# A change to a kernel

A Trainium2 kernel in raw Bass. Each change is traced through the code before it is run; then its result is given, and at the end why.

## The inputs

From the reference program:

~~~python
kernel_name = 'mk_vit_tower_d2_tok_img768_r4_87f92d'
~~~

The reference program's inputs, by name, type and shape:

~~~text
x: float32 [32, 96, 96, 3]
L0_tok_W_proj: float32 [768, 192]
L0_tok_b_proj: float32 [192]
L0_tok_cls_token: float32 [1, 1, 192]
L0_tok_pos_embedding: float32 [37, 192]
L0_attn_basis_w: float32 [64, 192]
L0_attn_core: float32 [64, 64]
L0_attn_head_residual: float32 [12, 64, 64]
L0_attn_value_w: float32 [192, 192]
L0_attn_value_b: float32 [192]
L0_ffn_w1: float32 [192, 96]
L0_ffn_b1: float32 [96]
L0_ffn_w2: float32 [96, 8]
L0_ffn_b2: float32 [8]
L0_ffn_down_w: float32 [8, 192, 256]
L0_ffn_down_b: float32 [8, 256]
L0_ffn_up_w: float32 [8, 256, 192]
L0_ffn_gamma: float32 [192]
L0_ffn_beta: float32 [192]
L1_attn_w_qkv: float32 [192, 768]
L1_attn_temp: float32 [12, 1]
L1_attn_w_out: float32 [768, 192]
L1_attn_b_out: float32 [192]
L1_ffn_router_w: float32 [192, 8]
L1_ffn_w_gate: float32 [8, 192, 192]
L1_ffn_w_up: float32 [8, 192, 192]
L1_ffn_w_down: float32 [8, 192, 192]
L1_ffn_ws_gate: float32 [192, 768]
L1_ffn_ws_up: float32 [192, 768]
L1_ffn_ws_down: float32 [768, 192]
L1_ffn_sg_w: float32 [192, 1]
L1_ffn_sg_b: float32 [1]
~~~

## The kernel

This version passes the check below. Parts that the changes do not touch are left out, as marked.

~~~python
from contextlib import ExitStack
import concourse.bass as bass
from concourse import mybir
F32 = mybir.dt.float32
F32R = mybir.dt.float32r
U32 = mybir.dt.uint32
ALU = mybir.AluOpType
ACT = mybir.ActivationFunctionType
X = mybir.AxisListType.X
D = 192
DR = D - 128
NI, NTOK = 32, 37
# ... lines 13 to 16 left out
KP = 6
# ... lines 18 to 64 left out
    def at(self, c, k):
        assert c * self.per + k > 0, self.name
        return c * self.per + k
# ... lines 68 to 84 left out
def body(nc, a, ctx):
# ... lines 86 to 94 left out
    pack = sb("pack", [128, K_ALL])
# ... lines 96 to 135 left out
    x_high = [room.take("patches_high%d" % n, [128, KP * NT], F32R) for n in range(3)]
# ... lines 137 to 156 left out
    x_raw, x_low = [[t[i][:, t[2]:t[2] + KP * NT] for t in x_at] for i in (0, 1)]
# ... lines 158 to 167 left out
    def plain(eng):
        eng.sem_inc(wait_taken, 1)
# ... lines 170 to 173 left out
    def n_early(c):
        return (0, 1, 3, 5)[c]
# ... lines 176 to 191 left out
    def norm_moments(dve, n):
        for p in range(NP):
            dve.wait_ge(PREP["st"].sem, PREP["st"].at(n, p + 1))
            plain(dve)
# ... lines 196 to 226 left out
    def turned_dve(dve, n, u, bank):
        dve.wait_ge(PREP["xh"].sem, PREP["xh"].at(n, 1))
        dve.tensor_tensor(parts(u)[1], banks[:, bank, 0:NT], parts(u)[0].bitcast(F32),
                          ALU.subtract).then_inc(PREP["xl"].sem, 1)
# ... lines 231 to 233 left out
    def rest_dve(dve, n, u, bank):
        r = parts(u)[2]
        dve.wait_ge(PREP["rh"].sem, PREP["rh"].at(n, 1))
        dve.tensor_tensor(r[64:128], banks[64:128, bank, 0:NT], r[64:128].bitcast(F32),
                          ALU.subtract).then_inc(PREP["rl"].sem, 1)
# ... lines 239 to 241 left out
    MISC, GB = 7, 6
    def gates_dve(dve, S, c, part, first_layer, bank=MISC):
# ... lines 244 to 248 left out
        def step(ins, wait=True):
# ... lines 250 to 255 left out
        if part == 0:
# ... lines 257 to 265 left out
            plain(dve)
# ... lines 267 to 269 left out
            dve.tensor_tensor(ex, lg, w8(tp[:, :, 0:1]), ALU.subtract).then_inc(S["gs"].sem, 1)
# ... lines 271 to 291 left out
    def gates_act(act, S, c, first_layer):
        act.wait_ge(S["gs"].sem, S["gs"].at(c, 1))
        if not first_layer:
            act.activation(rt[:, 7, :, 4:5], rt[:, 7, :, 4:5], ACT.Exp).then_inc(S["ga"].sem, 1)
            act.wait_ge(S["ga"].sem, S["ga"].at(c, 1))
        act.activation(rt[:, 1, :, 0:8], rt[:, 1, :, 0:8], ACT.Exp).then_inc(S["ge"].sem, 1)
    def gates_pe(pe, S, c, bank=MISC, gx=gx):
        pe.wait_ge(S["gx"].sem, S["gx"].at(c, S["gx"].per))
        plain(pe)
# ... lines 301 to 303 left out
    def gates_out(dve, S, c, w, bank=MISC):
# ... lines 305 to 316 left out
    M0 = new_mix("ffn0", 20, 1)
# ... lines 318 to 327 left out
    def router_act(act, n, bank=MISC):
        act.wait_ge(r1_done.sem, r1_done.at(n, 1))
        act.activation(g1[:], banks[0:96, bank, 0:NT], ACT.Gelu, bias=pack[0:96, K_B1:K_B1 + 1]).then_inc(r1_act.sem, 1)
    def logits_pe(pe, n, bank=MISC):
# ... lines 332 to 335 left out
        mm.then_inc(M0["lg"].sem, 1)
    setup, const_in = sem("setup_vec"), sem("const_in")
    x_in = [sem("patches%d_in" % n) for n in range(NC)]
    x_hi, x_lo, x_lo0 = sem("patches_high"), sem("patches_low"), sem("first_patches_low")
# ... lines 340 to 344 left out
    tok_done, h0_done = sig("tok_done", 2), sig("tok_added", 2)
# ... lines 346 to 361 left out
    T_BANK, L_BANK, V_BANK, MISC0 = 5, 7, 6, 4
# ... lines 363 to 367 left out
    def repeat(eng, n, k):
        t, s = ((xa[0], "xh"), (xa[1], "xl"), (xa[2], "rl"))[k]
        v = t[:].bitcast(F32).rearrange("q (i n) -> q i n", i=IMG).unsqueeze(2).to_broadcast([128, IMG, GH, NTOK])
        eng.wait_ge(PREP[s].sem, PREP[s].at(n_early(n), 1))
        if k == 2:
            eng.wait_ge(PREP["rh"].sem, PREP["rh"].at(n_early(n), 1))
# ... lines 374 to 391 left out
    def latents_dve(dve, n):
        dve.wait_ge(lat_ev.sem, lat_ev.at(n, 1))
        dve.tensor_tensor(ls[64:128], banks[64:128, L_BANK, 0:NT], ls[64:128].bitcast(F32),
                          ALU.subtract).then_inc(lat_low.sem, 1)
# ... lines 396 to 405 left out
    def less_max_dve(dve, n, p):
        S = banks[0:RT, S_BANK[p % 2], 0:NH * NTOK].rearrange("q (h m) -> q h m", h=NH)
# ... lines 408 to 412 left out
        dve.tensor_tensor(sx[:, p].rearrange("q (h m) -> q h m", h=NH), S,
                          sm[:, p, 0].unsqueeze(2).to_broadcast([RT, NH, NTOK]), ALU.subtract).then_inc(sub_done.sem, 1)
    def exps_act(act, n):
        act.wait_ge(sub_done.sem, sub_done.at(n, NP))
        for p in range(NP):
            act.activation(sx[:, p], sx[:, p], ACT.Exp).then_inc(e_done.sem, 1)
# ... lines 419 to 424 left out
    def probs_act(act, n, p):
        act.wait_ge(pt_done.sem, pt_done.at(n, p + 1))
        if p >= 2:
            act.wait_ge(c_done.sem, c_done.at(n, p - 1))
        elif n:
            act.wait_ge(c_done.sem, c_done.at(n - 1, p + 3))
        own = pts[:, p % 2].rearrange("q g i t -> q g (i t)").rearrange("q g (a n) -> q g a n", n=NTOK)
        turned = banks[0:VR, L_BANK, 0:NT].rearrange("q (i a s n) -> q i (a s) n", i=2, a=2, s=2)
        act.activation(own[:, :, 0:4:3, :], turned.rearrange("q i g n -> q g i n"), ACT.Copy).then_inc(pt_ev.sem, 1)
# ... lines 434 to 436 left out
        rec = sm[:, p, 1]
        dve.wait_ge(c_done.sem, c_done.at(n, p + 1))
        dve.reciprocal(rec, ctx_out[:, :, HD]).then_inc(rec_done.sem, 1)
        dve.wait_ge(rec_done.sem, rec_done.at(n, p + 1))
        dve.tensor_tensor(normed.rearrange("q (h d) -> q h d", h=NH), ctx_out[:, :, 0:HD],
                          rec.unsqueeze(2).to_broadcast([RT, NH, HD]), ALU.mult).then_inc(c_n.sem, 1)
        dve.wait_ge(c_n.sem, c_n.at(n, p + 1))
        dve.wait_ge(vb_done.sem, vb_done.at(n, 1))
        dve.tensor_tensor(h1(n * NP + p), h1(n * NP + p), normed, ALU.add).then_inc(c_h.sem, 1)
    def value_bias_pool(pool, n):
        pool.wait_ge(PREP["xn"].sem, PREP["xn"].at(n_early(n), NP))
        pool.tensor_tensor(hc(n * NP), hc(n * NP), row["vb"].unsqueeze(1).to_broadcast([RT, NP, D]),
                           ALU.add).then_inc(vb_done.sem, 1)
    def latents_pe(pe, n):
        turned_wait(pe, n_early(n))
        b = [w[:, o:o + 128] for o in (0, 128) for w in (w0h, w0l)]
        if n:
            pe.wait_ge(pt_ev.sem, pt_ev.at(n - 1, NP))
        split_pass(pe, banks[:, L_BANK, 0:NT], b, (xa[0][:], xa[1][:], xa[2][:])).then_inc(lat_done.sem, 1)
    def u_pe(pe, n, j):
        m = slice(128 * j, 128 * j + 128)
        if j == 0:
            pe.wait_ge(lat_low.sem, lat_low.at(n, 1))
        if j == 1:
            pe.wait_ge(lat_ev.sem, lat_ev.at(n, 3))
        if j >= 2:
            s = u_ev2 if j % 2 else u_ev
            pe.wait_ge(s.sem, s.at(n, j // 2))
        pe.matmul(banks[:, U_BANK[j % 2], 0:NT], mh[:, m], ls[:], start=True, stop=False)
        pe.matmul(banks[:, U_BANK[j % 2], 0:NT], ml[:, m], ls[:], start=False, stop=True).then_inc(u_done.sem, 1)
    def scores_pe(pe, n, p):
        if p == 0:
            pe.wait_ge(u_ev.sem, u_ev.at(n, NJ // 2))
            pe.wait_ge(u_ev2.sem, u_ev2.at(n, NJ // 2))
        if p >= 2:
            pe.wait_ge(sub_done.sem, sub_done.at(n, p - 1))
        for i in range(2):
            mm = pe.matmul(banks[0:RT, S_BANK[p % 2], NJ * NTOK * i:NJ * NTOK * (i + 1)], lbd[:, 2 * p + i, :],
                           uh[:, 2 * p + i], start=True, stop=True)
        mm.then_inc(s_done.sem, 1)
    def values_pe(pe, n, p):
        if p == 0:
            for r in rep_done:
                pe.wait_ge(r.sem, r.at(n, 1))
        else:
            pe.wait_ge(v_ev.sem, v_ev.at(n, p))
        for i in range(2):
            x0, x1, x2 = (xrep[:, k, 2 * p + i, :] for k in range(3))
            H, L, RH, RL = (w[:, o:o + D] for o in (256, 256 + D) for w in (w0h, w0l))
            seq = [(x0, H), (x0, L), (x2, RH), (x2, RL), (x1, H)]
            for k, (st, m) in enumerate(seq):
                mm = pe.matmul(banks[0:VR, V_BANK, D * i:D * i + D], st, m, start=(k == 0), stop=(k == 4))
        mm.then_inc(v_done.sem, 1)
    def probs_pe(pe, n, p):
        pe.wait_ge(e_done.sem, e_done.at(n, p + 1))
        if p:
            pe.wait_ge(pt_ev.sem, pt_ev.at(n, p))
        else:
            pe.wait_ge(sub_done.sem, sub_done.at(n, NP))
        for g in range(NG):
            mm = pe.transpose(banks[0:VR, L_BANK, RT * g:RT * g + RT], sx[:, p, VR * g:VR * (g + 1)], ident[0:RT, 0:RT])
        mm.then_inc(pt_done.sem, 1)
    def context_pe(pe, n, p):
        pe.wait_ge(pt_ev.sem, pt_ev.at(n, p + 1))
        pe.wait_ge(v_ev.sem, v_ev.at(n, p + 1))
        if n and p >= 2:
            pe.wait_ge(c_h.sem, c_h.at(n, p - 1))
        if not n and p:
            pe.wait_ge(c_h.sem, c_h.at(n, p))
        out = banks[0:RT, x_bank(n, p), 0:NH * HW].rearrange("q (a j s f) -> q a s j f", a=2, j=GH, s=2)
        vv = vbd[:, p].rearrange("q i (a j s) f -> q i a s j f", a=2, j=GH)
        for g in range(NG):
            for i in range(2):
                mm = pe.matmul(out[:, g // 2, g % 2], pts[:, p % 2, g, i, :], vv[:, i, g // 2, g % 2],
                               start=(i == 0), stop=(i == 1))
        mm.then_inc(c_done.sem, 1)
    with nc.Block() as block:
        @block.sync
        def _(sp):
            def patches(n):
# ... lines 517 to 522 stand in the diff
            sp.dma_start(const[:], a["const"]).then_inc(const_in, 16)
            sp.dma_start(watt_raw[:, SZ_ATT0:], a["w_att0"]).then_inc(attw_in, 16)
# ... lines 525 to 531 stand in the diff
            weights(1)
            patches(3)
            weights(2)
            sp.wait_ge(tok_done.sem, tok_done.at(3, 2))
            sp.dma_start(up_raw[:, :, 1, :], a["w_up0_r"].rearrange("q (t f) -> q t f", f=DR)).then_inc(f0_in[3], 16)
            sp.wait_ge(gates_ready, 1)
            sp.dma_start(gates_hbm[0], g_rows[:]).then_inc(gates_stored, 16)
        @block.gpsimd
        def _(pool):
            def patches_low(n):
                pool.wait_ge(x_hi, n + 1)
                pool.tensor_tensor(x_low[n], x_raw[n], x_high[n % 3][:].bitcast(F32), ALU.subtract).then_inc(x_lo, 1)
            def weights_low(k):
                m = slice(1024 * k, 1024 * k + 1024)
# ... lines 546 to 568 stand in the diff
        @block.scalar
        def _(act):
            def patches_high(n):
                act.wait_ge(x_in[n], 16)
                if n == 3:
                    act.wait_ge(tok_done.sem, tok_done.at(0, 2))
                act.activation(x_high[n % 3][:], x_raw[n], ACT.Copy).then_inc(x_hi, 1)
            def weights_high(k):
                m = slice(1024 * k, 1024 * k + 1024)
                act.wait_ge(f0_in[k // 2], 16)
                if k < 4:
                    act.wait_ge(tok_done.sem, tok_done.at(min(k + 1, 2), 2))
                act.activation(big0_h[:, m], big0_raw[:, SZ_FFN0:2 * SZ_FFN0][:, m], ACT.Copy).then_inc(f0_hi, 1)
            patches_high(0)
            act.wait_ge(tokw_in, 16)
# ... lines 584 to 617 stand in the diff
                u_act(act, 1, j)
# ... lines 619 to 633 stand in the diff
            dve.memset(gx[:], 0.0).then_inc(setup, 1)
            dve.memset(lbd, 0.0).then_inc(setup, 1)
            dve.memset(pts[:], 0.0).then_inc(probs_zero, 1)
            dve.wait_ge(x_hi, 1)
            dve.tensor_tensor(x_low[0], x_raw[0], x_high[0][:].bitcast(F32), ALU.subtract).then_inc(x_lo0, 1)
            for k in range(2):
                m = slice(SZ_TOK // 2 * k, SZ_TOK // 2 * (k + 1))
                dve.wait_ge(tokw_hi, k + 1)
# ... lines 642 to 647 stand in the diff
                                  row["pos"].unsqueeze(1).to_broadcast([RT, 2, D]), ALU.add).then_inc(h0_done.sem, 1)
            def stats_of(n, tile):
                norm_stats(dve, n, tile, range(NP))
                if n:
                    dve.wait_ge(PREP["xn"].sem, PREP["xn"].at(n - 1, NP))
# ... lines 653 to 658 stand in the diff
            dve.wait_ge(setup, 6)
            dve.tensor_scalar(hset[:, 1, :], hset[:, 2, :], 1.0 / NH, None, ALU.mult).then_inc(setup, 1)
            dve.wait_ge(setup, 7)
# ... lines 662 to 672 stand in the diff
            dve.wait_ge(setup, 10)
            dve.tensor_tensor(ml[:], flat, mh[:].bitcast(F32), ALU.subtract).then_inc(setup, 1)
            norm_offset(dve, n_early(0))
            dve.wait_ge(attw_hi, 1)
            dve.tensor_tensor(w0l, watt_raw[:, SZ_ATT0:], w0h.bitcast(F32), ALU.subtract).then_inc(attw_lo, 1)
            turned_dve(dve, n_early(0), None, T_BANK)
            rest_dve(dve, n_early(0), None, T_BANK)
            for b in range(2):
                dve.tensor_copy(vmask[:, 6 * b:6 * b + 6].rearrange("q (j s) -> q j s", s=2),
                                const[0:VR, C_VM:C_VM + GH].unsqueeze(2).to_broadcast([VR, GH, 2])).then_inc(sum_cols, 1)
            repeat(dve, 0, 1)
            repeat(dve, 0, 2)
            for i in range(2):
                tok_add(1, i)
            latents_dve(dve, 0)
            dve.wait_ge(sum_cols, 2)
            for p in range(NP):
                dve.tensor_copy(vbd[:, p, :, :, HD], vmask[:].unsqueeze(1).to_broadcast([VR, 2, NH])).then_inc(sum_cols, 1)
            dve.wait_ge(h0_done.sem, h0_done.at(1, 2))
            plain(dve)
            stats_of(n_early(1), NP)
            for j in range(1, NJ, 2):
                u_dve(dve, 0, j)
            tok_add(2, 0)
            norm_offset(dve, n_early(1))
            for p in range(NP):
                less_max_dve(dve, 0, p)
                values_dve(dve, 0, p)
                if p == 1:
                    tok_add(2, 1)
            turned_dve(dve, n_early(1), None, T_BANK)
            context_dve(dve, 0, 0)
            rest_dve(dve, n_early(1), None, T_BANK)
            repeat(dve, 1, 1)
            context_dve(dve, 0, 1)
            repeat(dve, 1, 2)
            tok_add(3, 0)
            context_dve(dve, 0, 2)
            context_dve(dve, 0, 3)
            dve.wait_ge(c_h.sem, c_h.at(0, NP))
            plain(dve)
            stats_of(n_gates(0), 0)
            latents_dve(dve, 1)
            norm_offset(dve, n_gates(0))
            for j in range(1, NJ, 2):
                u_dve(dve, 1, j)
            values_dve(dve, 1, 0)
            values_dve(dve, 1, 1)
            turned_dve(dve, n_gates(0), 0, MISC0)
            rest_dve(dve, n_gates(0), 0, MISC0)
            less_max_dve(dve, 1, 0)
            less_max_dve(dve, 1, 1)
            values_dve(dve, 1, 2)
            less_max_dve(dve, 1, 2)
            values_dve(dve, 1, 3)
            gates_dve(dve, M0, 0, 0, True, MISC0)
            less_max_dve(dve, 1, 3)
            gates_dve(dve, M0, 0, 1, True, MISC0)
            gates_dve(dve, M0, 0, 2, True, MISC0)
            gates_out(dve, M0, 0, 0, MISC0)
            tok_add(3, 1)
        @block.tensor
        def _(pe):
            def tok(n, p):
# ... lines 737 to 743 stand in the diff
                    s = slice(k * NT + p * RT, k * NT + (p + 1) * RT)
                    w = slice(k * D, (k + 1) * D)
                    if n == 0 and p == 0 and k % 3 == 0:
                        pe.wait_ge(tokw_lo, k // 3 + 1)
                    pe.matmul(out, x_high[n % 3][:, s], wt_h[:, w], start=(k == 0), stop=False)
                    pe.matmul(out, x_high[n % 3][:, s], wt_l[:, w], start=False, stop=False)
                    mm = pe.matmul(out, x_low[n][:, s], wt_h[:, w], start=False, stop=(k == KP - 1))
                if p % 2:
                    mm.then_inc(tok_done.sem, 1)
            def rest_turned(n, xn_, bank):
                pe.wait_ge(PREP["xl"].sem, PREP["xl"].at(n, 1))
                turn_rest_pe(pe, n, xn_, bank)
            for p in range(NP):
                tok(0, p)
            for p in range(NP):
                tok(1, p)
            pe.wait_ge(const_in, N_CONST)
            turn_pe(pe, n_early(0), xn1, T_BANK)
            rest_turned(n_early(0), xn1, T_BANK)
            pe.wait_ge(attw_lo, 1)
            latents_pe(pe, 0)
            tok(2, 0)
            tok(2, 1)
            pe.wait_ge(setup, 11)
            for j in range(NJ):
                u_pe(pe, 0, j)
            values_pe(pe, 0, 0)
            scores_pe(pe, 0, 0)
            scores_pe(pe, 0, 1)
            values_pe(pe, 0, 1)
            tok(2, 2)
            tok(2, 3)
            scores_pe(pe, 0, 2)
            values_pe(pe, 0, 2)
            scores_pe(pe, 0, 3)
            values_pe(pe, 0, 3)
            pe.wait_ge(probs_zero, 1)
            pe.wait_ge(sum_cols, 2 + NP)
            probs_pe(pe, 0, 0)
            turn_pe(pe, n_early(1), xn1, T_BANK)
            probs_pe(pe, 0, 1)
            context_pe(pe, 0, 0)
            rest_turned(n_early(1), xn1, T_BANK)
            tok(3, 0)
            tok(3, 1)
            context_pe(pe, 0, 1)
            probs_pe(pe, 0, 2)
            context_pe(pe, 0, 2)
            probs_pe(pe, 0, 3)
            context_pe(pe, 0, 3)
            latents_pe(pe, 1)
            values_pe(pe, 1, 0)
            for j in range(NJ):
                u_pe(pe, 1, j)
            values_pe(pe, 1, 1)
            turn_pe(pe, n_gates(0), xn[:, 0], MISC0)
            scores_pe(pe, 1, 0)
            rest_turned(n_gates(0), xn[:, 0], MISC0)
            scores_pe(pe, 1, 1)
            values_pe(pe, 1, 2)
            pe.wait_ge(r0_lo, 1)
            router_pe(pe, 0, 0, MISC0)
            scores_pe(pe, 1, 2)
            values_pe(pe, 1, 3)
            logits_pe(pe, 0, MISC0)
            scores_pe(pe, 1, 3)
            tok(3, 2)
            tok(3, 3)
            gates_pe(pe, M0, 0, MISC0)
            probs_pe(pe, 1, 0)
            probs_pe(pe, 1, 1)
    def plan(**at):
        return at
    late = Room(nc, att0_at, END)
    ws = late.take("w", [128, QJ, NT])
    heads = late.take("heads", [128, QJ * 128], F32R)
    pq_h = late.take("token_weights_high", [128, NT + IMG], F32R)
    pq_l = late.take("token_weights_low", [128, NT + IMG], F32R)
    sq = nc.alloc_sbuf_tensor_at("w2", [128, QJ, NT], F32, offset=late.low)
    cl = late.take("ctx_low", [128, QJ, NT], F32R)
# ... lines 824 to 898 left out
    def acc_out_wait(eng, w):
        S, c = (M0, w) if w < NC else (M1, w - NC)
        eng.wait_ge(S["ae"].sem, S["ae"].at(c, 2))
    def acc_turned_wait(eng, w):
        S, c = (M0, w) if w < NC else (M1, w - NC)
# ... lines 904 to 917 left out
    def x_stats(dve, n, tile):
        if n == n_att(0):
            dve.wait_ge(fh.sem, fh.at(0, NP))
            plain(dve)
# ... lines 922 to 946 left out
    def route_dve(dve, c):
# ... lines 948 to 956 left out
        plain(dve)
# ... lines 958 to 960 left out
        dve.tensor_tensor(th[:, :, 0:1], tp[:, :, 0:1], tp[:, :, 1:2], ALU.subtract).then_inc(M1["gs"].sem, 1)
# ... lines 962 to 1011 left out
    with nc.Block() as block:
# ... lines 1013 to 1061 left out
        def _(pool):
            def group_low_first(g):
                pool.wait_ge(g_hi, 3 * g + 3)
                half_low(g, 0)
                pool.tensor_tensor(groups[g].dn_l[:], groups[g].dn_raw[:], groups[g].dn_h[:].bitcast(F32),
                                   ALU.subtract).then_inc(g_lo, 1)
            def group_low_second(g):
                half_low(g, 1)
                pool.tensor_tensor(groups[g].re[:, :, 1, :], groups[g].re_raw[:, :, 1, :], groups[g].re[:, :, 0, :].bitcast(F32),
                                   ALU.subtract).then_inc(g_lo, 1)
            def half_low(g, s):
                pool.tensor_tensor(groups[g].gu_l[:, s], groups[g].gu_raw[:, s], groups[g].gu_h[:, s].bitcast(F32),
                                   ALU.subtract).then_inc(g_lo, 1)
            def att_weights_low(k):
                pool.wait_ge(at_hi, k + 1)
                if k < 3:
                    pool.tensor_tensor(att_cols(mid_l, k), att_cols(mid_raw_l, k), att_cols(mid_h, k).bitcast(F32),
                                       ALU.subtract).then_inc(at_lo, 1)
                else:
                    pool.tensor_tensor(wo_halves[:, :, 1, :], wo_raw[:, :, 1, :], wo_halves[:, :, 0, :].bitcast(F32),
                                       ALU.subtract).then_inc(at_lo, 1)
# ... lines 1083 to 1089 left out
            def ctx_low(c, j):
                pool.wait_ge(S3["zh"].sem, S3["zh"].at(c, j + 1))
                pool.tensor_tensor(cl[:, j], ws[:, j], ch[:, j].bitcast(F32), ALU.subtract).then_inc(S3["zl"].sem, 1)
# ... lines 1093 to 1098 left out
            def product_low(s):
                pool.wait_ge(high_done, s + 1)
                pool.tensor_tensor(zl[:, s % RING1], zg[:, s % RING1], zh[:, s % RING1].bitcast(F32),
                                   ALU.subtract).then_inc(low_done, 1)
# ... lines 1103 to 1124 left out
            def window(w):
                m, A, Y, G = w - 3, PLAN[w], YPLAN, GATES0
                for t in range(tiles_of(w)):
# ... lines 1128 to 1132 left out
                    if w < 2 and t == EARLY["moments"]:
                        norm_pool(pool, n_early(w + 2))
# ... lines 1135 to 1142 left out
                    if w == 1 and t == 11:
                        pool.wait_ge(rw_hi, 1)
                        pool.tensor_tensor(rws[:, 2 * SZ_RT:], rws_raw[:, 2 * SZ_RT:], rws[:, 0:2 * SZ_RT].bitcast(F32),
                                           ALU.subtract).then_inc(rw_lo, 1)
# ... lines 1147 to 1156 left out
        def _(act):
# ... lines 1158 to 1191 left out
            def mixture_copies(w):
# ... lines 1193 to 1197 left out
                S = M0 if w < NC else M1
# ... lines 1199 to 1215 left out
            def gates_of(t, c, G):
# ... lines 1217 to 1221 left out
                if t == G["turn"]:
                    turned_act(act, n, c % 2, MISC0)
                if t == G["rest"]:
                    rest_act(act, n, c % 2, MISC0)
                if t == G["router"]:
                    router_act(act, c, MISC0)
                if t == G["gexp"]:
                    gates_act(act, M0, c, True)
            def early(t, n, E):
                if t == E["norm"]:
                    act.wait_ge(PREP["t1"].sem, PREP["t1"].at(n_early(n) - 1, 1))
                    norm_act(act, n_early(n), n * NP, xn1)
                if t == E["turn"]:
                    turned_act(act, n_early(n), None, T_BANK)
                if t == E["rest"]:
                    rest_act(act, n_early(n), None, T_BANK)
# ... lines 1238 to 1244 left out
                if t == E["exps"]:
                    exps_act(act, n)
                if t == E["probs"]:
                    probs_act(act, n, 0)
                    probs_act(act, n, 1)
            def late_part(t, n, L):
                if t in L["probs"]:
                    probs_act(act, n, 2 + L["probs"].index(t))
# ... lines 1253 to 1312 left out
        def _(dve):
# ... lines 1314 to 1332 left out
            def less_max(c):
# ... lines 1334 to 1337 left out
                dve.tensor_tensor(img(lt), img(lt), wide(hs[:, 0, :]), ALU.subtract).then_inc(l_sub.sem, 1)
            def token_weights(c):
# ... lines 1340 to 1347 left out
                dve.tensor_tensor(pq_l[0:NH, 0:NT], lt, pq_h[0:NH, 0:NT].bitcast(F32), ALU.subtract).then_inc(pq_split.sem, 1)
            def token_factor(c):
# ... lines 1350 to 1354 left out
                dve.tensor_tensor(pq_l[0:NH, NT:PQ], hs[:, 3, :], pq_h[0:NH, NT:PQ].bitcast(F32),
                                  ALU.subtract).then_inc(pq_split.sem, 1)
# ... lines 1357 to 1382 left out
            def mixture_added(w):
                if w < NC:
                    if w:
                        dve.wait_ge(fh.sem, fh.at(w - 1, NP))
                    plain(dve)
                    for q in range(2):
                        dve.wait_ge(M0["po"].sem, M0["po"].at(w, q + 1))
# ... lines 1390 to 1397 left out
            def out_stats(c, p):
                dve.wait_ge(fadd.sem, fadd.at(c, p // 2 + 1))
                plain(dve)
                dve.bn_stats(ystats[:, p, :], y0[:, p, :]).then_inc(fst.sem, 1)
            def out_moments(c):
                for p in range(NP):
                    dve.wait_ge(fst.sem, fst.at(c, p + 1))
                    plain(dve)
# ... lines 1406 to 1408 left out
            def out_centred(c, p):
                dve.scalar_tensor_tensor(y0[:, p, :], y0[:, p, :], ymv[:, p, 0:1], row["gamma"],
                                         ALU.subtract, ALU.mult).then_inc(fx.sem, 1)
# ... lines 1412 to 1428 left out
            def early(t, n, E):
                if t in E["stats"]:
                    k = 2 * E["stats"].index(t)
                    norm_stats(dve, n_early(n), n * NP, (k, k + 1))
                if t == E["moments"]:
                    dve.wait_ge(PREP["xn"].sem, PREP["xn"].at(n_early(n) - 1, NP))
                    norm_moments(dve, n_early(n))
                if t == E["offset"]:
                    norm_offset(dve, n_early(n))
                if t == E["turn"]:
                    turned_dve(dve, n_early(n), None, T_BANK)
                if t == E["rest"]:
                    rest_dve(dve, n_early(n), None, T_BANK)
# ... lines 1442 to 1456 left out
            def gates_of(t, c, G):
                n = n_gates(c)
                if t in G["stats"]:
                    k = 2 * G["stats"].index(t)
                    if k == 0:
                        dve.wait_ge(c_h.sem, c_h.at(c, NP))
                        plain(dve)
# ... lines 1464 to 1469 left out
                if t == G["turn"]:
                    turned_dve(dve, n, c % 2, MISC0)
                if t == G["rest"]:
                    rest_dve(dve, n, c % 2, MISC0)
                for k in range(3):
                    if t == G["gates%d" % k]:
                        gates_dve(dve, M0, c, k, True, MISC0)
                if t == G["gturn"]:
                    gates_out(dve, M0, c, c, MISC0)
# ... lines 1479 to 1500 left out
            def attention(t, m, A):
# ... lines 1502 to 1527 left out
                if 0 <= m < NC:
                    if t == A["att_added"]:
                        att_added(m)
                    if t == A["d_stats"]:
                        dve.wait_ge(att1_h.sem, att1_h.at(m, 2))
                        plain(dve)
# ... lines 1534 to 1595 left out
        def _(pe):
# ... lines 1597 to 1697 left out
            def mixture_turned(w):
# ... lines 1699 to 1705 left out
                S, c = (M0, w) if w < NC else (M1, w - NC)
                turned_acc(S, c, MA)
            def early(t, n, E):
                if t == E["turn"]:
                    pe.wait_ge(c_h.sem, c_h.at(n - 1, NP))
                    turn_pe(pe, n_early(n), xn1, T_BANK)
                if t == E["rest"]:
                    pe.wait_ge(PREP["xl"].sem, PREP["xl"].at(n_early(n), 1))
                    turn_rest_pe(pe, n_early(n), xn1, T_BANK)
# ... lines 1715 to 1735 left out
            def gates_of(t, c, G):
                n, u = n_gates(c), c % 2
                if t == G["turn"]:
                    turn_pe(pe, n, xn[:, u], MISC0)
                if t == G["rest"]:
                    pe.wait_ge(PREP["xl"].sem, PREP["xl"].at(n, 1))
                    turn_rest_pe(pe, n, xn[:, u], MISC0)
                if t == G["router"]:
                    router_pe(pe, c, u, MISC0)
                if t == G["logits"]:
                    logits_pe(pe, c, MISC0)
                if t == G["gturn"]:
                    gates_pe(pe, M0, c, MISC0)
# ... lines 1749 to 1834 left out
def kernel(**inputs):
# ... lines 1836 to 1858 left out
    pack = np.zeros((128, K_ALL), np.float32)
# ... lines 1860 to 1877 left out
    arrays = {
        "const": constants(np), "sel": selectors(np), "pack": pack, "patches": x,
# ... lines 1880 to 1897 left out
~~~

## The check

Each version is built for the chip and then run in the instruction-level simulator with its race detector on. The run must end, and the outputs must be finite and agree with the reference within bounds. A version can fail by a data race, a semaphore race, a deadlock, NaN or inf, wrong values, a read of memory that it has not written, or a refusal by the build. The simulator fills memory that was never written with NaN and refuses most reads of bytes that still belong to an earlier tile. The race detector takes semaphore waits and drains, with what follows from them, as order. Queue order serves between TensorE's matmuls and transposes, except in the row-tile case below; on another engine it does not order a compute instruction's write after an earlier compute instruction's read, whatever the distance. It also counts as data races, when nothing orders them, two engines on one PSUM bank and 32-partition quadrant, reads included; two matmuls from different row tiles of one tiling mode into one bank and quadrant; and two Pool instructions in which different Q7 cores both read or both write the same 16 partitions, the cores being counted from each operand's start partition. A wait on an engine's compute instruction covers its earlier compute instructions. Most reads of SBUF or PSUM bytes last written under another tensor's name are refused, padding included.

## Change 1, to the kernel above

~~~diff
--- before.py
+++ after.py
@@ -517,6 +517,7 @@
                 sp.dma_start(x_raw[n], a["patches"][128 * n:128 * n + 128, :]).then_inc(x_in[n], 16)
             patches(0)
             sp.dma_start(wtok_raw[:, SZ_TOK:], a["w_tok"]).then_inc(tokw_in, 16)
+            patches(1)
             sp.dma_start(pack[:], a["pack"]).then_inc(const_in, 16)
             sp.dma_start(hrt, a["hrt"][:, 0:NH * RK].rearrange("q (h r) -> q h r", h=NH)).then_inc(const_in, 16)
             sp.dma_start(hset[:, 0, :], a["hrt"][:, NH * RK:]).then_inc(const_in, 16)
@@ -525,7 +526,6 @@
             def weights(k):
                 sp.dma_start(big0_raw[:, SZ_FFN0 + SZ_DN0 * k:SZ_FFN0 + SZ_DN0 * (k + 1)],
                              a["w_ffn0"][:, SZ_DN0 * k:SZ_DN0 * (k + 1)]).then_inc(f0_in[k], 16)
-            patches(1)
             patches(2)
             weights(0)
             sp.dma_start(w1s_raw[:, 2 * SZ_W1:], a["w_w1"]).then_inc(r0_in, 16)
@@ -546,23 +546,19 @@
                 pool.wait_ge(f0_hi, k + 1)
                 pool.tensor_tensor(big0_l[:, m], big0_raw[:, SZ_FFN0:2 * SZ_FFN0][:, m], big0_h[:, m].bitcast(F32),
                                    ALU.subtract).then_inc(f0_lo, 1)
-            patches_low(1)
             norm_pool(pool, n_early(0))
+            patches_low(2)
             value_bias_pool(pool, 0)
-            patches_low(2)
             norm_pool(pool, n_early(1))
+            patches_low(3)
             pool.wait_ge(r0_hi, 1)
             pool.tensor_tensor(w1s[:, 2 * SZ_W1:], w1s_raw[:, 2 * SZ_W1:], w1s[:, 0:2 * SZ_W1].bitcast(F32),
                                ALU.subtract).then_inc(r0_lo, 1)
             weights_low(0)
-            weights_low(1)
             value_bias_pool(pool, 1)
-            patches_low(3)
-            weights_low(2)
-            weights_low(3)
             norm_pool(pool, n_gates(0))
-            weights_low(4)
-            weights_low(5)
+            for k in range(1, 6):
+                weights_low(k)
             pool.wait_ge(f0_hi, 7)
             pool.tensor_tensor(up_halves[:, :, 1, :], up_raw[:, :, 1, :], up_halves[:, :, 0, :].bitcast(F32),
                                ALU.subtract).then_inc(f0_lo, 1)
@@ -584,34 +580,32 @@
             for k in range(2):
                 m = slice(SZ_TOK // 2 * k, SZ_TOK // 2 * (k + 1))
                 act.activation(wt_h[:, m], wtok_raw[:, SZ_TOK:][:, m], ACT.Copy).then_inc(tokw_hi, 1)
+            patches_high(1)
             act.wait_ge(attw_in, 16)
             act.activation(w0h, watt_raw[:, SZ_ATT0:], ACT.Copy).then_inc(attw_hi, 1)
-            patches_high(1)
+            patches_high(2)
             norm_act(act, n_early(0), 0, xn1)
             turned_act(act, n_early(0), None, T_BANK)
             rest_act(act, n_early(0), None, T_BANK)
             repeat(act, 0, 0)
             latents_act(act, 0)
             latents_apart_act(act, 0)
-            patches_high(2)
             for j in range(0, NJ, 2):
                 u_act(act, 0, j)
+            patches_high(3)
             act.wait_ge(r0_in, 16)
             act.activation(w1s[:, 0:2 * SZ_W1], w1s_raw[:, 2 * SZ_W1:], ACT.Copy).then_inc(r0_hi, 1)
-            weights_high(0)
-            weights_high(1)
             norm_act(act, n_early(1), NP, xn1)
             exps_act(act, 0)
-            patches_high(3)
             probs_act(act, 0, 0)
             turned_act(act, n_early(1), None, T_BANK)
             probs_act(act, 0, 1)
             rest_act(act, n_early(1), None, T_BANK)
             probs_act(act, 0, 2)
             repeat(act, 1, 0)
-            weights_high(2)
+            weights_high(0)
             probs_act(act, 0, 3)
-            weights_high(3)
+            weights_high(1)
             latents_act(act, 1)
             latents_apart_act(act, 1)
             for j in range(0, NJ, 2):
@@ -619,15 +613,17 @@
             norm_act(act, n_gates(0), 0, xn[:, 0])
             turned_act(act, n_gates(0), 0, MISC0)
             rest_act(act, n_gates(0), 0, MISC0)
+            weights_high(2)
+            weights_high(3)
+            router_act(act, 0, MISC0)
+            gates_act(act, M0, 0, True)
+            exps_act(act, 1)
             weights_high(4)
             weights_high(5)
-            router_act(act, 0, MISC0)
+            probs_act(act, 1, 0)
+            probs_act(act, 1, 1)
             act.wait_ge(f0_in[3], 16)
             act.activation(up_halves[:, :, 0, :], up_raw[:, :, 1, :], ACT.Copy).then_inc(f0_hi, 1)
-            gates_act(act, M0, 0, True)
-            exps_act(act, 1)
-            probs_act(act, 1, 0)
-            probs_act(act, 1, 1)
         @block.vector
         def _(dve):
             dve.memset(mhalf[:], -0.5).then_inc(setup, 1)
@@ -642,6 +638,8 @@
                 dve.tensor_tensor(wt_l[:, m], wtok_raw[:, SZ_TOK:][:, m], wt_h[:, m].bitcast(F32), ALU.subtract).then_inc(tokw_lo, 1)
             dve.wait_ge(const_in, N_CONST)
             dve.tensor_tensor(row["pos"], row["pos"], row["bproj"], ALU.add).then_inc(setup, 1)
+            dve.wait_ge(x_hi, 2)
+            dve.tensor_tensor(x_low[1], x_raw[1], x_high[1][:].bitcast(F32), ALU.subtract).then_inc(x_lo0, 1)
             def tok_add(n, i):
                 dve.wait_ge(tok_done.sem, tok_done.at(n, i + 1))
                 dve.tensor_tensor(hc(n * NP + 2 * i, 2), banks[0:RT, i, 0:2 * D].rearrange("q (p f) -> q p f", p=2),
@@ -653,6 +651,11 @@
                 norm_moments(dve, n)
             def turned(n, c, bank):
                 turned_dve(dve, n, c, bank)
+            for i in range(2):
+                tok_add(0, i)
+            dve.wait_ge(h0_done.sem, h0_done.at(0, 2))
+            plain(dve)
+            stats_of(n_early(0), 0)
             dve.tensor_reduce(hset[:, 1, :], hrt.rearrange("p h r -> p r h"), X, ALU.add).then_inc(setup, 1)
             dve.wait_ge(setup, 5)
             dve.tensor_tensor(hset[:, 2, :], hset[:, 0, :], hset[:, 1, :], ALU.subtract).then_inc(setup, 1)
@@ -662,11 +665,6 @@
             dve.tensor_tensor(hrt, hrt, hset[:, 1, :].unsqueeze(1).to_broadcast([128, NH, RK]), ALU.add).then_inc(setup, 1)
             dve.wait_ge(setup, 8)
             dve.tensor_scalar(hrt, hrt, RK ** -0.5, None, ALU.mult).then_inc(setup, 1)
-            for i in range(2):
-                tok_add(0, i)
-            dve.wait_ge(h0_done.sem, h0_done.at(0, 2))
-            plain(dve)
-            stats_of(n_early(0), 0)
             dve.wait_ge(setup, 9)
             flat = hrt.rearrange("q h r -> q (h r)")
             dve.tensor_copy(mh[:], flat).then_inc(setup, 1)
@@ -737,7 +735,7 @@
                 out = banks[0:RT, p // 2, D * (p % 2):D * (p % 2) + D]
                 if p == 0:
                     pe.wait_ge(x_hi, n + 1)
-                    pe.wait_ge(x_lo if n else x_lo0, max(n, 1))
+                    pe.wait_ge(x_lo if n >= 2 else x_lo0, n - 1 if n >= 2 else n + 1)
                 if n and p % 2 == 0:
                     pe.wait_ge(h0_done.sem, h0_done.at(n - 1, p // 2 + 1))
                 for k in range(KP):
~~~

### Trace

1. Hunks in order.
- SP: `patches(1)` moves ahead of the `pack` and `hrt` loads (`x_raw[1]`, `x_in[1]`).
- Pool: `patches_low(1)` goes; `patches_low(2)`, `patches_low(3)`, `value_bias_pool(1)` and `weights_low` are reordered (`x_lo`, `f0_lo`, `vb_done`).
- ACT: `patches_high(1..3)` move earlier; `weights_high(0..5)` and the `up_halves` copy move later (`x_hi`, `f0_hi`).
- DVE: it makes `x_low[1]`, raising `x_lo0`. `tok_add(0, i)` and `stats_of(n_early(0), 0)` move above the `hset`/`hrt` chain (banks 0 and 1, `hc`, `row["pos"]`, `setup`).
- PE: `tok` waits on `x_lo0` for n<2 and on `x_lo` for n>=2.

2. Do the new counts match? `x_lo0` gets 1 for n=0 and 2 for n=1; `tok(0,0)` waits 1 and `tok(1,0)` waits 2. Pool gives `x_lo` 1 for n=2 and 2 for n=3; PE waits n-1, so 1 and 2. ACT raises `x_hi` in order 1, 2, 3, 4, and each low part waits n+1. Each semaphore has one producing engine. The counts agree.

3. Can `patches_high(3)` overwrite `x_high[0]` too early? It still has `act.wait_ge(tok_done.sem, tok_done.at(0, 2))`. PE's tok(0) waited for `x_lo0` >= 1, so DVE's read of `x_high[0]` is covered too. `x_high[1]` has no second writer. Closed.

4. Can `weights_high` destroy patch data, if it shares those bytes? The layout of `x_at` is left out. The k<4 waits remain: k=0 waits for tok(1), k=1 to 3 for tok(2). Behind tok(1) now stands DVE's `x_low[1]` through `x_lo0` >= 2, so the moved read is covered. Chunks 4 and 5 still follow those waits on ACT. Pool follows through `f0_hi`.

5. Is there a cycle? Pool `patches_low(3)` needs `x_hi` 4, which ACT gives after `u_act(0, j)`, needing PE's u passes and not Pool's later work. `weights_low(0)` needs `weights_high(0)`, after `probs_act(0, 2)` and `repeat(act, 1, 0)`; context 0 needs only `vb_done` 1, which Pool gave earlier. ACT's `gates_act` needs logits, and PE issues `logits_pe` after `router_act` can run. `exps_act(1)` needs `less_max_dve(1, 3)`, placed before gates part 1. ACT waits for `f0_in[3]` last; that DMA needs tok(3,3), which PE reaches without it. No cycle shows in the printed lines.

6. Does the `setup` chain still count? `mhalf` 1, `gx` 2, `lbd` 3, `row["pos"]` 4, the reduce 5, then waits 5, 6, 7, 8, 9, 10. The values are unchanged, and moving `tok_add` changes none of them.

7. Who orders the moved `tok_add` after its operands? The writer is `dve.tensor_tensor(row["pos"], row["pos"], row["bproj"], ALU.add).then_inc(setup, 1)`, which takes `setup` to 4. The readers, `tok_add(0, 0)` and `tok_add(0, 1)`, use `row["pos"].unsqueeze(1)`. Formerly the waits for `setup` 5 to 8 stood between them, each covering the add. Now none does.

8. Could another wait cover it? Between them stand `dve.wait_ge(x_hi, 2)`, raised by ACT after `x_in[1]` and ACT work that waits on nothing from that add; the `x_low[1]` subtraction; and `tok_done.at(0, 1)`. The last needs tok(0,0) and tok(0,1), which wait for `x_hi` 1, `x_lo0` 1 and `tokw_lo` 1 and 2. DVE raises all of those before the add. The increment after the add is `x_lo0` = 2, first waited on by tok(1,0), behind `tok_done(0, 1)` and `tok_done(0, 2)`. No path leads from the add's completion to either read.

9. Does DVE queue order or the one intervening subtraction serve? The Trainium skill's VectorE page says DRAIN does not make a same-engine read-after-write safe; it measured one intervening op removing the stale read. That is an observation of data, while the detector takes waits and drains as order. The kernel also waits on `sum_cols` 2 across several intervening DVE instructions. The suspicion stays open as a fault.

10. Is the moved `stats_of` sound? `dve.wait_ge(h0_done.sem, h0_done.at(0, 2))` covers both adds and everything earlier on DVE, `mhalf` included. It comes too late for the `row["pos"]` reads.

11. Weighing: counts, rings and progress close. The fault is the unordered write of `row["pos"]` against its read in `tok_add(0, 0)`, then `tok_add(0, 1)`, present on every schedule since no wait covers it. The forecast is a data race in SBUF on the Vector engine; the values would probably be right, as one long instruction stands between.

Verdict before the run: it fails with a data race (chance of passing: 14 in 100).

### Result

The version failed with a data race.

~~~text
RaceCondition: Single-core race (core 0)
READ(pack) without proper synchronization with prior op WRITE(pack) which is DVE instruction #8, but this READ is only synchronized with DVE instructions through #7.
Prior Instruction I-278 : DVE TensorTensor wait:S[const_in]>=64 out=[dt.float32@pack_set:[[1187, 74], [1, 192]]] in=[dt.float32@pack_set:[[1187, 74], [1, 192]], dt.float32@pack_set+192:[[1187, 74], [1, 192]]] op=AluOpType.add  update:S[setup_vec]++1
Current Instruction I-282 : DVE TensorTensor wait:S[tok_done]>=1 out=[dt.float32@h_set:[[3072, 74], [1, 384]]] in=[dt.float32@banks_set:[[4096, 74], [1, 384]], dt.float32@pack_set:[[1187, 74], [0, 2], [1, 192]]] op=AluOpType.add  update:S[tok_added]++1
~~~

## Trying a fix

Steps 7 and 8 found it: I-278 is the `row["pos"]` addition in `pack`, raising `setup_vec`; I-282 is `tok_add(0, 0)`, whose `tok_done` wait covers DVE only through #7, not #8. `setup` 4 must be awaited before both moved additions.

~~~diff
--- before.py
+++ after.py
@@ -652,4 +652,5 @@
             def turned(n, c, bank):
                 turned_dve(dve, n, c, bank)
+            dve.wait_ge(setup, 4)
             for i in range(2):
                 tok_add(0, i)
~~~

The three `setup` memsets and the `row["pos"]` addition make exactly 4, so the wait orders the write before both reads and changes no count. Every producer of those 4 stands earlier on DVE, so it cannot deadlock, and later increments follow it. The remaining risk is a race this one hid: the reordered patch and weight work, whose buffers partly share left-out layouts. The retained `tok_done` waits and the count checks of steps 2 to 6 make that unlikely. Chance of passing: 88 in 100.

The patched version passed the check.

The pass confirms that waiting for `setup` 4 cures the fault in the simulator, with no second failure behind it; it was not run on a chip. The wait adds only the order that both reads need and keeps every move of the change. No run tested a single hunk alone, so none is proven separately.

## Why change 1 failed

The rule comes from the check text: the detector takes waits and drains as order, so a DVE read of bytes that an earlier DVE instruction wrote needs one.

In the passing kernel `dve.wait_ge(setup, 5)` and the `setup` waits for 6 to 8 stood above `tok_add(0, i)` and covered the add.

Harm on a chip is unclear. The Trainium skill's VectorE page does not count DRAIN as making such a read safe, yet reports a measurement in which one intervening DVE op removed the stale read. Here the `x_low[1]` subtraction intervenes, which is no guarantee for these operands.

The trace in hindsight. The forecast of the trace was right. Step 7 found the lost waits, and step 8 decided the case by showing that `tok_done` 1 does not cover the add.

Step 8 has one false phrase: "DVE raises all of those before the add". `x_hi` 1 is raised by ACT in `patches_high(0)`; DVE raises `x_lo0` 1 and `tokw_lo` 1 and 2. The conclusion stands, since that ACT work does not follow the add.

Step 9's doubt, whether queue order or one intervening instruction serves the detector, is settled: neither does. Step 4 rested on the left-out `x_at` layout. The patched version's pass supports the conclusions of steps 2 to 6 and 10 for the simulator only.

To carry over. When a block is moved up its queue past semaphore waits on its own engine, check for each operand it reads or writes whether one of those waits covered an earlier conflicting access, and whether a remaining wait or drain, traced through the other engines where needed, still covers that access.
